# A change to a kernel

A Trainium2 kernel in raw Bass. Each change is traced through the code before it is run; then its result is given, and at the end why.

## The inputs

From the reference program:

~~~python
kernel_name = 'mk_perceiver_d1_seqx_r2_0635d6'
~~~

The reference program's inputs, by name, type and shape:

~~~text
x: float32 [32, 32, 1024]
ctx_512: float32 [32, 257, 256]
L0_xattn_Wq: float32 [1024, 1024]
L0_xattn_Wkv_expand: float32 [2048, 256]
L0_xattn_Wout: float32 [1024, 1024]
L0_attn_nu_log: float32 [128]
L0_attn_theta_log: float32 [128]
L0_attn_B_re: float32 [128, 1024]
L0_attn_B_im: float32 [128, 1024]
L0_attn_C_re: float32 [1024, 128]
L0_attn_C_im: float32 [1024, 128]
L0_attn_D: float32 [1024]
L0_ffn_in_gamma: float32 [1024]
L0_ffn_in_beta: float32 [1024]
L0_ffn_agg_w: float32 [1024, 1024]
L0_ffn_agg_b: float32 [1024]
L0_ffn_pn_gamma: float32 [1024]
L0_ffn_pn_beta: float32 [1024]
L0_ffn_d1_w: float32 [1024, 4096]
L0_ffn_d1_b: float32 [4096]
L0_ffn_d2_w: float32 [4096, 1024]
L0_ffn_d2_b: float32 [1024]
L0_ffn_bc_w: float32 [1024, 1024]
L0_ffn_bc_b: float32 [1024]
L0_ffn_gate_w: float32 [1024, 1024]
L0_ffn_gate_b: float32 [1024]
L0_ffn_out_gamma: float32 [1024]
L0_ffn_out_beta: float32 [1024]
~~~

## The kernel

This version passes the check below. Parts that the changes do not touch are left out, as marked.

~~~python
from contextlib import ExitStack
import concourse.bass as bass
from concourse import mybir
F32 = mybir.dt.float32
I32 = mybir.dt.int32
ALU = mybir.AluOpType
ACT = mybir.ActivationFunctionType
AX = mybir.AxisListType
P = 128
BANK = 512
TWO_PI = 6.283185307179586
MASKED = -1.0e38
LN_EPS = 1e-5
FFN_EPS = 1e-6
class Count:
    def __init__(self, sem):
        self.sem, self.n, self.term = sem, 0, 0
    def one(self, instruction, by=1):
        instruction.then_inc(self.sem, by)
        self.n += by
        return self.term + self.n
    def enter(self, turn, per_turn):
        self.start, self.per_turn, self.term = self.n, per_turn, turn * per_turn
    def leave(self, turns):
        assert self.n - self.start == self.per_turn, (self.n - self.start, self.per_turn)
        self.n, self.term = self.start + turns * self.per_turn, 0
def build(nc, x, xT, ctxT_d, wkT_d, wvT_d, wqT_d, woT_d, bT_d, cT_d, nu_log, theta_log, Dskip,
          in_gamma, in_beta, agg_w, agg_b, pn_gamma, pn_beta, d1_w, d1_b, d2_w, d2_b,
          bc_w, bc_b, gate_w, gate_b, out_gamma, out_beta, out):
    NB, SQ, D = x.shape
    L = 256
    HEADS = 16
    HD = D // HEADS
    KD, KL = D // P, L // P
    BT = P // SQ
    G = NB // BT
    TG = G // 2
    NST = nu_log.shape[0]
    HID = 4 * D
    NJ = 4
    W4 = D // NJ
    H4 = HID // NJ
    STEPS = 4
    assert SQ == 32 and P == NST and L == 2 * P and W4 == 256 and H4 == 2 * BANK and TG * P == BANK
    x_t = x.rearrange("b s d -> (b s) d").rearrange("(g p) d -> g p d", p=P)
    out_t = out.rearrange("b s d -> (b s) d").rearrange("(g p) d -> g p d", p=P)
    with ExitStack() as ctx:
        mem = ctx.enter_context(nc.sbuf_tensor("mem", [P, 53200], F32))
        ps = ctx.enter_context(nc.psum_tensor("ps", [P, 8 * BANK], F32))
        top = [0]
        def take(cols, at=None):
            lo = top[0] if at is None else at
            if at is None:
                top[0] += cols
            assert lo + cols <= 53200, lo + cols
            return mem[:, lo:lo + cols]
        def shaped(ap, **dims):
            return ap.rearrange("p (" + " ".join(dims) + ") -> p " + " ".join(dims), **dims)
        SLOT = 2 * D
        R_WQ = 0
        R_WKV = KD * D
        R_O = R_WKV + KL * 2 * D
        R_WO = R_O + G * D
        R_BC = R_WO + KD * D
        R_T = R_BC + 4 * D
# ... lines 66 to 78 left out
        R_U = R_T + 8 * D
# ... lines 80 to 83 left out
        QUAD, TOK = KD // 2, 2 * P
# ... lines 85 to 101 left out
        R_STATE = top[0]
        state = [shaped(take(2 * BT * 48), c=2, b=BT, t=48) for _ in range(2)]
        stmp = shaped(take(2 * P), c=2, b=BT, t=SQ)
        R_H = top[0]
        hT = shaped(take(2 * P), c=2, b=BT, t=SQ)
        R_SKIP = top[0]
# ... lines 108 to 140 left out
        ones = take(P)
        causal = take(SQ)
        group_mask = take(NJ)
        small = take(176)
        mvz = shaped(take(2 * G), g=G, c=2)
        zscale = take(G)
        zshift = take(G)
        mv8 = shaped(take(2 * G), g=G, c=2)
        veps8 = take(G)
        rs8 = take(G)
        power8 = take(G)
        tT = shaped(take(2 * P), c=2, m=P)
        ring = [take(SLOT, R_T + (1 + i) * SLOT) for i in range(3)]
        resident = [take(SLOT, R_WKV + i * SLOT) for i in range(2)] + [take(SLOT, R_O + i * SLOT) for i in range(4)] \
            + [take(SLOT, R_WO + i * SLOT) for i in range(4)] \
            + [take(SLOT, R_BC), take(SLOT, R_U + 6 * D), take(SLOT, R_BC + SLOT), take(SLOT, R_U + 2 * D)]
        bc_slot = resident[0:2] + resident[6:8]
        RING, RES = len(ring), len(resident)
        assert R_STATE + 2 * 2 * BT * 48 + 2 * P == R_U + 8 * D
        D1P = 2 * KD
        D2P = HID // P // 2
        PIECES = D1P + D2P
        assert (PIECES - RES) % RING == 0
        s6 = shaped(small[:, 0:12], a=2, c=6)
        mv = small[:, 12:14]
        veps = small[:, 14:15]
        rstd = small[:, 15:16]
        power = small[:, 16:17]
        mx = small[:, 17:33]
        rs = small[:, 33:49]
        ri = small[:, 49:65]
        ssm = small[:, 65:85]
        apow = shaped(small[:, 85:100], l=5, c=3)
        gam = small[:, 100:101]
        s6x = shaped(small[:, 160:172], a=2, c=6)
        mvx = small[:, 172:174]
        s6f = small[:, 101:107]
        s24 = shaped(small[:, 107:131], j=NJ, c=6)
        ssmk = small[:, 131:133]
        powers8 = small[:, 133:141]
        half = small[:, 141:142]
        scratch = small[:, 142:143]
        vz = small[:, 144:152]
        t_sum = [small[:, 152 + e:153 + e] for e in range(2)]
        t_nm = [small[:, 154 + e:155 + e] for e in range(2)]
        t_ssd = [small[:, 156 + e:157 + e] for e in range(2)]
        t_rs = [small[:, 158 + e:159 + e] for e in range(2)]
        x2_d = nc.dram_tensor("x2_spill", [G, P, D], F32, kind="Internal").ap()
        gate_d = nc.dram_tensor("gate_spill", [G, P, D], F32, kind="Internal").ap()
        def bank(i, cols=BANK):
            return ps[:, i * BANK:i * BANK + cols]
        TA, TB = bank(0), bank(1)
        def sem(name):
            return ctx.enter_context(nc.semaphore(name))
        const_ready = sem("const_ready")
        warm_ready = sem("warm_ready")
        ssm_in = sem("ssm_in")
        gam_ready = sem("gam_ready")
        ssm_pool = sem("ssm_pool")
        ssm_act = sem("ssm_act")
        ssm_arg = sem("ssm_arg")
        dve_chain = sem("dve_chain")
        pool_chain = sem("pool_chain")
        ctx_in = [sem(f"ctx_in{g}") for g in range(2)]
        wk_in = [sem(f"wk_in{h}") for h in range(4)]
        wv_in = sem("wv_in")
        xs_in = [sem(f"xs_in{g}") for g in range(2)]
        xT_in = [sem(f"xT_in{g}") for g in range(2)]
        wq_in = [sem(f"wq_in{q}") for q in range(4)]
        wo_in = sem("wo_in")
        b_in, c_in = sem("b_in"), sem("c_in")
        c_negated = sem("c_negated")
        state_zero = sem("state_zero")
        mean_diag, mean_full, xc_ready = sem("mean_diag"), sem("mean_full"), sem("xc_ready")
        v8_ready, rs_ready = sem("v8_ready"), sem("rs_ready")
        proj_full, proj_evac = sem("proj_full"), sem("proj_evac")
        wq_sums, x_sums = sem("wq_sums"), sem("x_sums")
        q_full, q_read = sem("q_full"), sem("q_read")
        first_copied = sem("first_copied")
        probs_zero = sem("probs_zero")
        x_loaded = sem("x_loaded")
        dskip_loaded = sem("dskip_loaded")
        a_full, a_free = sem("a_full"), sem("a_free")
        b_full, b_free = sem("b_full"), sem("b_free")
        var_ready = sem("var_ready")
        rstd_ready = sem("rstd_ready")
        o_full, o_evac = sem("o_full"), sem("o_evac")
        s_full, s_read = sem("s_full"), sem("s_read")
        shifted_ready = sem("shifted_ready")
        exp_ready = sem("exp_ready")
        pT_ready = sem("pT_ready")
        y_full, y_read = sem("y_full"), sem("y_read")
        x1n_ready = sem("x1n_ready")
        xd_ready = sem("xd_ready")
        bu_full, bu_evac = sem("bu_full"), sem("bu_evac")
        h_ready = sem("h_ready")
        c_full, c_read = sem("c_full"), sem("c_read")
        par_loaded = sem("par_loaded")
        gbias_loaded, dbias_loaded = sem("gbias_loaded"), sem("dbias_loaded")
        gw_loaded = sem("gw_loaded")
        slot_in = [sem(f"slot_in{i}") for i in range(RING)]
        slot_used = sem("slot_used")
        res_wkv, res_o, res_wo = sem("res_wkv"), sem("res_o"), sem("res_wo")
        res_one = {r: sem(f"res_one{r}") for r in range(9, RES)}
        zv_ready, zr_ready = sem("zv_ready"), sem("zr_ready")
        st_in, st_full = sem("st_in"), sem("st_full")
        tn_ready = sem("tn_ready")
        z_ready = sem("z_ready")
        hsum_ready, hid_ready = sem("hsum_ready"), sem("hid_ready")
        g_full, g_read = sem("g_full"), sem("g_read")
        tanh_ready = sem("tanh_ready")
        x2_stored = sem("x2_stored")
        agg_loaded, agg_full = sem("agg_loaded"), sem("agg_full")
        old_loaded, zx_loaded = sem("old_loaded"), sem("zx_loaded")
        pick_ready, hl_ready, cl_full = sem("pick_ready"), sem("hl_ready"), sem("cl_full")
        bc_in, bc_full = [sem(f"bc_in{i}") for i in range(4)], sem("bc_full")
        gate_stored = sem("gate_stored")
        gate_in, x2_in = ([sem(f"{name}{i}") for i in range(G)] for name in ("gate_in", "x2_in"))
        gamma_ready = sem("gamma_ready")
        bc_ready = sem("bc_ready")
        tail_in = sem("tail_in")
        bb_full, bb_read = sem("bb_full"), sem("bb_read")
        sum_ready, nm_ready, ssd_ready, rs_done, c_ready = (sem(n) for n in ("sum_ready", "nm_ready", "ssd_ready", "rs_done", "c_ready"))
        xb_full = sem("xb_full")
        fin_ready = sem("fin_ready")
        xd_half, bzero = sem("xd_half"), sem("bzero")
        zshift_ready = sem("zshift_ready")
        passed_dve, passed_pe = sem("passed_dve"), sem("passed_pe")
        out_done = sem("out_done")
        block = ctx.enter_context(nc.Block())
        K0, V0, K1, V1, PROJ = 0, KD, 2 * KD, 3 * KD, 4 * KD
        NP = KD // 2
        P1, P6, P7, P5, P2, P4, P3 = range(1, 8)
        U2, U3, C22, U4, C11, C21, C12 = range(1, 8)
        Q_END = 7 * 2 * NP
        def q_bank(p, product):
            return bank((1, 2, 3, 0)[(7 * p + product - P1) % 4], TOK)
        def score_bank(t, e):
            if t < TG:
                return bank(4 + 2 * (t // 2) + e)[:, t % 2 * TOK:(t % 2 + 1) * TOK]
            return bank((4 if t == TG + 1 else 6) + e, TOK)
        RESIDENT_Q = [2, 4, 5, 8, 9, 12, 14, 16, 18, 20, 22, 24, 27, 29]
        STREAMED_Q = [q for q in range(PIECES) if q not in RESIDENT_Q]
        AGG = KD // 2
        OLD = G - 2
        FIRST = [8, 42, 66, 96, 123]
        GAPS = [(2, 0, 1)] + [(2, 2, 1)] * (STEPS - 1)
        HID_A, HID_B = 11, 18
        def gates_after(step, q):
            first = FIRST[step] + sum(GAPS[step])
            return first + (q + 1) * (FIRST[step + 1] - first) // PIECES
        def half_done(step, q):
            u = gates_after(step, q)
            return divmod(u // KD - 1, 2) if u % KD == 0 and u != gates_after(step, q - 1) else None
        def used_to(step, q):
            assert q in STREAMED_Q
            return AGG - 1 + step * len(STREAMED_Q) + STREAMED_Q.index(q) + 1
        def piece_source(q):
            return d1_w[q] if q < D1P else d2_w[q - D1P]
        def as_piece(slot, q):
            return shaped(slot, j=NJ, n=BANK) if q < D1P else shaped(slot, j=2, n=D)
        @block.sync
        def _(sp):
            sp.dma_start(ctxT[0], ctxT_d[0]).then_inc(ctx_in[0], 16)
            sp.dma_start(x_all[:, 0:TG, :], x_t[0:TG].rearrange("g p d -> p g d")).then_inc(xs_in[0], 16)
            sp.dma_start(wvT, wvT_d).then_inc(wv_in, 16)
            sp.dma_start(xcT[0], xT[0]).then_inc(xT_in[0], 16)
            for q in range(2):
                sp.dma_start(wqT[:, q], wqT_d[q]).then_inc(wq_in[q], 16)
            sp.dma_start(x_all[:, TG:G, :], x_t[TG:G].rearrange("g p d -> p g d")).then_inc(xs_in[1], 16)
            for q in range(2, 4):
                sp.dma_start(wqT[:, q], wqT_d[q]).then_inc(wq_in[q], 16)
            sp.dma_start(xcT[1], xT[1]).then_inc(xT_in[1], 16)
            sp.dma_start(ctxT[1], ctxT_d[1]).then_inc(ctx_in[1], 16)
            for name, w in (("in_g", in_gamma), ("in_b", in_beta), ("agg_b", agg_b), ("pn_g", pn_gamma),
                            ("pn_b", pn_beta), ("d2_b", d2_b), ("bc_b", bc_b)):
                for j in range(NJ):
                    sp.dma_start(packed[name][32 * j:32 * j + 32, :],
                                 w[None, j * W4:(j + 1) * W4].broadcast_to([32, W4])).then_inc(par_loaded, 16)
            sp.wait_ge(q_full, Q_END)
            sp.dma_start(woT, woT_d).then_inc(wo_in, 16)
            sp.dma_start(bT, bT_d).then_inc(b_in, 16)
            sp.wait_ge(q_read, Q_END)
            sp.dma_start(dskip, Dskip[None, :].broadcast_to([P, D])).then_inc(dskip_loaded, 16)
            sp.wait_ge(proj_full, PROJ)
            sp.dma_start(cT, cT_d).then_inc(c_in, 16)
            def load_resident(r, signal):
                sp.dma_start(as_piece(resident[r], RESIDENT_Q[r]), piece_source(RESIDENT_Q[r])).then_inc(signal, 16)
            sp.wait_ge(s_full, G)
            sp.dma_start(x_in, x_t[0, :, :]).then_inc(x_loaded, 16)
            sp.dma_start(gate_bias, gate_b[None, :].broadcast_to([P, D])).then_inc(gbias_loaded, 16)
            sp.dma_start(shaped(ring[0], j=2, n=D), agg_w[0]).then_inc(slot_in[0], 16)
            def store_x2(g):
                sp.wait_ge(c_read, 2 * g + 3)
                sp.dma_start(x2_d[g, :, :], x2).then_inc(x2_stored, 16)
            def next_x(g):
                sp.wait_ge(y_read, 2 * g)
                sp.dma_start(x_in, x_t[g, :, :]).then_inc(x_loaded, 16)
            next_x(1)
            sp.wait_ge(o_full, 2 * G)
            for m in (1, 2):
                sp.dma_start(shaped(ring[m], j=2, n=D), agg_w[m]).then_inc(slot_in[m], 16)
            sp.dma_start(gw, gate_w).then_inc(gw_loaded, 16)
            for r in range(2):
                load_resident(r, res_wkv)
            for i in range(1, G // 2):
                next_x(2 * i)
                store_x2(2 * i - 2)
                next_x(2 * i + 1)
                store_x2(2 * i - 1)
                sp.wait_ge(y_full, 4 * i)
                load_resident(1 + i, res_o)
            sp.wait_ge(y_full, 2 * G)
            sp.dma_start(agg_last, agg_w[AGG - 1]).then_inc(agg_loaded, 16)
            load_resident(5, res_o)
            for r in (6, 7, 8):
                load_resident(r, res_wo)
            store_x2(G - 2)
            sp.wait_ge(xd_ready, G)
            for j in range(NJ):
                sp.dma_start(d1_bias[32 * j:32 * j + 32, :],
                             d1_b[None, j * H4:(j + 1) * H4].broadcast_to([32, H4])).then_inc(dbias_loaded, 16)
            sp.wait_ge(bu_full, G)
            load_resident(10, res_one[10])
            def load_bc(n):
                sp.dma_start(shaped(bc_slot[n], j=2, n=D), bc_w[n]).then_inc(bc_in[n], 16)
            m = AGG - 1
            for step in range(STEPS):
                for q in STREAMED_Q:
                    sp.wait_ge(slot_used, m - RING + 1)
                    sp.dma_start(as_piece(ring[m % RING], q), piece_source(q)).then_inc(slot_in[m % RING], 16)
                    m += 1
                    if step == 0 and q == 3:
                        sp.wait_ge(agg_full, 1)
                        load_resident(9, res_one[9])
                    if step == 0 and q == 15:
                        sp.wait_ge(h_ready, G)
                        load_resident(11, res_one[11])
                    if step == 0 and q == 7:
                        sp.wait_ge(c_full, 2 * G)
                        store_x2(G - 1)
                    if step == 0 and q == 21:
                        load_resident(12, res_one[12])
                    if step == 0 and q == 10:
                        sp.wait_ge(x2_stored, 16 * G)
                        sp.wait_ge(zv_ready, 2)
                        load_resident(13, res_one[13])
                    if step == STEPS - 1 and q == 10:
                        load_bc(0)
            for n in range(1, AGG):
                load_bc(n)
            sp.dma_start(t_gamma, out_gamma[None, :].broadcast_to([P, D])).then_inc(tail_in, 16)
            sp.dma_start(t_beta, out_beta[None, :].broadcast_to([P, D])).then_inc(tail_in, 16)
            def bring_back(t):
                if t < G - 1:
                    sp.wait_ge(gate_stored, 16 * (t + 2))
                    sp.dma_start(gate_back[:, t, :], gate_d[t, :, :]).then_inc(gate_in[t], 16)
                sp.dma_start(x_back[:, t, :], x2_d[t, :, :]).then_inc(x2_in[t], 16)
            for t in range(2):
                bring_back(t)
            sp.wait_ge(slot_used, used_to(STEPS - 1, PIECES - 1))
            for t in range(2, 4):
                bring_back(t)
            sp.wait_ge(bc_full, 1)
            for t in range(4, G):
                bring_back(t)
            for t in range(G):
                sp.wait_ge(fin_ready, 2 * t + 2)
                sp.dma_start(out_t[t, :, :], x_back[:, t, :]).then_inc(out_done, 16)
            sp.wait_ge(out_done, 16 * G)
        @block.gpsimd
        def _(pool):
            chain = Count(pool_chain)
            def then(instruction):
                pool.wait_ge(pool_chain, chain.one(instruction))
            def ones_where_zero(ap, base, pattern, fill=1.0):
                return nc.gpsimd.affine_select(out=ap, in_=ap, compare_op=ALU.not_equal, fill=fill, base=base,
                                               pattern=pattern, channel_multiplier=1)
            then(nc.gpsimd.memset(ident, 0.0))
            then(ones_where_zero(ident, 0, [[-1, P]]))
            then(nc.gpsimd.memset(power8, -0.5))
            nc.gpsimd.memset(ones, 1.0).then_inc(const_ready, 1)
            quad = shaped(probsT[:, 0, :], j=BT, k=SQ)
            then(nc.gpsimd.memset(quad, 0.0))
            then(nc.gpsimd.affine_select(out=quad, in_=quad, compare_op=ALU.is_ge, fill=MASKED, base=0,
                                         pattern=[[-SQ, BT], [-1, SQ]], channel_multiplier=1))
            for j in range(BT):
                then(nc.gpsimd.tensor_copy(causal[32 * j:32 * j + 32, :], quad[32 * j:32 * j + 32, j, :]))
            then(nc.gpsimd.memset(power, -0.5))
            then(nc.gpsimd.memset(powers8, -0.5))
            then(nc.gpsimd.memset(half, 0.5))
            nc.gpsimd.memset(group_mask, 0.0).then_inc(const_ready, 1)
            def power_of(dst, src, exponent):
                return nc.gpsimd.tensor_tensor(dst, src, exponent, ALU.pow)
            for g in range(2):
                tiles = slice(g * TG, (g + 1) * TG)
                pool.wait_ge(v8_ready, g + 1)
                power_of(rs8[:, tiles], veps8[:, tiles], power8[:, tiles]).then_inc(rs_ready, 1)
            pool.wait_ge(const_ready, 2)
# ... lines 440 to 449 left out
            def residual(g, xd=xd):
                pool.wait_ge(var_ready, g + 1)
                power_of(rstd, veps, power).then_inc(rstd_ready, 1)
                if xd is not xd_last and g:
                    pool.wait_ge(c_read, 2 * g + 1)
                if g == 0:
                    pool.wait_ge(dskip_loaded, 16)
                pool.wait_ge(x1n_ready, g + 1)
                nc.gpsimd.tensor_tensor(xd, x1n, dskip, ALU.mult).then_inc(xd_half, 1)
                pool.wait_ge(xd_half, g + 1)
                nc.gpsimd.tensor_tensor(xd, xd, x1, ALU.add).then_inc(xd_ready, 1)
# ... lines 461 to 473 left out
            def deviation(n):
                pool.wait_ge(var_ready, n)
                power_of(rstd, veps, power).then_inc(rstd_ready, 1)
# ... lines 477 to 496 left out
        def _(act):
            A = Count(a_free)
            def copy(dst, src):
                return nc.scalar.activation(dst, src, ACT.Copy)
            def bank_a(dst, src=None):
                act.wait_ge(a_full, A.term + A.n + 1)
                A.one(copy(dst, shaped(TA, k=4, n=P) if src is None else src))
            for h in range(4):
                act.dma_start(wkT[:, h], wkT_d[h]).then_inc(wk_in[h], 16)
            act.dma_start(ssm[:, 0:1], nu_log[:, None]).then_inc(ssm_in, 16)
            act.dma_start(ssm[:, 1:2], theta_log[:, None]).then_inc(ssm_in, 16)
            def projected(p, dst):
                act.wait_ge(proj_full, p + 1)
                copy(dst, bank(p % 3)).then_inc(proj_evac, 1)
            def keys(p):
                if p == K1:
                    act.wait_ge(s_full, TG)
                projected(p, kT[:, p % KD, :])
            def values(p):
                if p == V1:
                    act.wait_ge(o_full, 2 * TG)
                t, n = divmod(p % KD, 2)
                projected(p, v[:, t, n * BANK:(n + 1) * BANK])
            def first_product(p):
                act.wait_ge(q_full, 7 * p + P1)
                if p:
                    act.wait_ge(q_read, 7 * (p - 1) + C11)
                copy(q_first, q_bank(p, P1)).then_inc(first_copied, 1)
            def exponentials(t):
                act.wait_ge(shifted_ready, t + 1)
                if t % TG == 0:
                    act.wait_ge(rs_ready, t // TG + 1)
                nc.scalar.activation(soft[(t + 1) % 3], soft[(t + 1) % 3], ACT.Exp, scale=rs8[:, t:t + 1]).then_inc(exp_ready, 1)
            def attended(t):
                for n in range(2):
                    act.wait_ge(o_full, 2 * t + n + 1)
                    copy(oT[:, t, :, 64 * n:64 * n + 64], shaped(bank(4 + n), k=KD, t=64)).then_inc(o_evac, 1)
# ... lines 534 to 577 left out
            def bu(g):
                act.wait_ge(bu_full, g + 1)
                for c in range(2):
                    last = nc.scalar.activation(state[0][:, c, :, 16:16 + SQ],
                                                shaped(bank(6)[:, c * P:(c + 1) * P], b=BT, t=SQ),
                                                ACT.Copy, scale=gam)
                last.then_inc(bu_evac, 1)
# ... lines 585 to 596 left out
            def z_load(t, turned):
                act.wait_ge(b_full, turned)
                act.dma_start(zst, x2_d[t, :, :]).then_inc(zx_loaded, 16)
            def z_norm(t):
                act.wait_ge(zx_loaded, 16 * t + 16)
                act.wait_ge(zshift_ready, 1 if t < OLD else 2)
                nc.scalar.activation(zst, zst, ACT.Identity, scale=zscale[:, t:t + 1], bias=zshift[:, t:t + 1])\
                    .then_inc(z_ready, 1)
            def tanh(t, tile):
                act.wait_ge(g_read, 2 * t + 4)
                nc.scalar.activation(tile, tile, ACT.Tanh, scale=0.5).then_inc(tanh_ready, 1)
            def half_gate(step, q):
                t, n = half_done(step, q)
                if n == 0:
                    if t + 1 < G:
                        z_norm(t + 1)
                    return
                if t + 1 < G:
                    bank_a(zT[:, 0:4, :])
                if t + 2 < G:
                    z_load(t + 2, G + t + 2 + step + (1 if q >= HID_B else 0))
                tanh(t, gate_out)
                act.wait_ge(tanh_ready, t + 1)
                act.dma_start(gate_d[t, :, :], gate_out).then_inc(gate_stored, 16)
            def gelu(step, i):
                act.wait_ge(hsum_ready, 2 * step + i + 1)
                part = hid[:, i * BANK:(i + 1) * BANK]
                nc.scalar.activation(part, part, ACT.Gelu).then_inc(hid_ready, 1)
            def thought():
                bank_a(tT, shaped(TA[:, 0:2 * P], c=2, m=P))
# ... lines 627 to 662 left out
        def _(dve):
            chain = Count(dve_chain)
            B = Count(b_free)
            def then(instruction):
                dve.wait_ge(dve_chain, chain.one(instruction))
            def bank_b(dst, src=None):
                dve.wait_ge(b_full, B.term + B.n + 1)
                B.one(nc.vector.tensor_copy(dst, shaped(TB, k=4, n=P) if src is None else src))
            def settled():
                dve.sem_inc(passed_dve, 1)
            def norm(dst, src, n):
                dve.wait_ge(rstd_ready, n + 1)
                return nc.vector.tensor_scalar(dst, src, mv[:, 0:1], rstd, ALU.subtract, ALU.mult)
            col = [ssm[:, i:i + 1] for i in range(20)]
            ts, tt, stt = nc.vector.tensor_scalar, nc.vector.tensor_tensor, nc.vector.scalar_tensor_tensor
# ... lines 678 to 709 left out
            def tile_stats(t):
                if t % TG == 0:
                    dve.wait_ge(xs_in[t // TG], 16)
                for i in range(2):
                    ins = nc.vector.bn_stats(s6[:, i, :], x_all[:, t, i * BANK:(i + 1) * BANK])
                    chain.one(ins) if i == 0 else then(ins)
                settled()
                then(nc.vector.bn_aggr(mv8[:, t, :], s6))
            def mean_diagonals(g):
                tiles = slice(g * TG, (g + 1) * TG)
                ts(veps8[:, tiles], mv8[:, tiles, 1], LN_EPS, float(HD), ALU.add, ALU.mult).then_inc(v8_ready, 1)
                if g:
                    dve.wait_ge(mean_full, g)
                for t in range(TG):
                    last = ts(diag[:, t, :], ident, mv8[:, g * TG + t, 0:1], None, ALU.mult)
                last.then_inc(mean_diag, 1)
            def centre(g, ks):
                dve.wait_ge(mean_full, g + 1)
                dve.wait_ge(xT_in[g], 16)
                for k in ks:
                    tt(xcT[g][:, k, :], xcT[g][:, k, :], bank((3, 6)[g]), ALU.subtract).then_inc(xc_ready, 1)
            def wq_s12(p):
                w, (s1, s2, s4) = wqT[:, p], wq_sum[p]
                dve.wait_ge(wq_in[p], 16)
                tt(s1, w[:, lo, P:2 * P], w[:, hi, P:2 * P], ALU.add).then_inc(wq_sums, 1)
                dve.wait_ge(wq_sums, 4 * p + 1)
                tt(s2, s1, w[:, lo, 0:P], ALU.subtract).then_inc(wq_sums, 1)
            def wq_s34(p):
                w, (s1, s2, s4) = wqT[:, p], wq_sum[p]
                tt(w[:, lo, P:2 * P], w[:, lo, 0:P], w[:, lo, P:2 * P], ALU.subtract).then_inc(wq_sums, 1)
                dve.wait_ge(wq_sums, 4 * p + 2)
                tt(s4, w[:, hi, 0:P], s2, ALU.subtract).then_inc(wq_sums, 1)
            def x_t1(g):
                dve.wait_ge(xc_ready, KD * (g + 1))
                if g:
                    dve.wait_ge(q_full, 7 * (NP - 1) + P1)
                tt(x_sum[g][0], xcT[g][:, lo, late], xcT[g][:, lo, early], ALU.subtract).then_inc(x_sums, 1)
            def x_t2(g):
                dve.wait_ge(x_sums, 4 * g + 1)
                if g:
                    dve.wait_ge(q_full, 7 * (NP - 1) + P7)
                tt(x_sum[g][1], xcT[g][:, hi, late], x_sum[g][0], ALU.subtract).then_inc(x_sums, 1)
            def x_t3(g):
                tt(xcT[g][:, lo, late], xcT[g][:, hi, late], xcT[g][:, lo, late], ALU.subtract).then_inc(x_sums, 1)
            def x_t4(g):
                dve.wait_ge(x_sums, 4 * g + 2)
                if g:
                    dve.wait_ge(q_full, 7 * (NP - 1) + P2)
                tt(x_sum[g][2], xcT[g][:, hi, early], x_sum[g][1], ALU.subtract).then_inc(x_sums, 1)
            def u2(p):
                dve.wait_ge(first_copied, p + 1)
                dve.wait_ge(q_full, 7 * p + P6)
                if p:
                    dve.wait_ge(q_read, 7 * p)
                tt(q_u2, q_first, q_bank(p, P6), ALU.add).then_inc(q_read, 1)
            def u3(p):
                dve.wait_ge(q_full, 7 * p + P7)
                dve.wait_ge(q_read, 7 * p + U2)
                tt(q_u3, q_u2, q_bank(p, P7), ALU.add).then_inc(q_read, 1)
            def quarter22(p):
                dve.wait_ge(q_full, 7 * p + P5)
                dve.wait_ge(q_read, 7 * p + U3)
                tt(qT[:, NP + p % NP, late], q_u3, q_bank(p, P5), ALU.add).then_inc(q_read, 1)
            def u4(p):
                tt(q_u2, q_u2, q_bank(p, P5), ALU.add).then_inc(q_read, 1)
            def quarter11(p):
                dve.wait_ge(q_full, 7 * p + P2)
                tt(qT[:, p % NP, early], q_first, q_bank(p, P2), ALU.add).then_inc(q_read, 1)
            def quarter21(p):
                dve.wait_ge(q_full, 7 * p + P4)
                tt(qT[:, NP + p % NP, early], q_u3, q_bank(p, P4), ALU.add).then_inc(q_read, 1)
            def quarter12(p):
                dve.wait_ge(q_full, 7 * p + P3)
                dve.wait_ge(q_read, 7 * p + U4)
                tt(qT[:, p % NP, late], q_u2, q_bank(p, P3), ALU.add).then_inc(q_read, 1)
            def shifted(t):
                dve.wait_ge(s_full, t + 2 - t % 2 if t < TG else t + 1)
                sc = soft[(t + 1) % 3]
                if t >= 3:
                    dve.wait_ge(pT_ready, t - 2)
                mask = causal[:, None, :].broadcast_to([P, HEADS // 2, SQ])
                for e in range(2):
                    ins = tt(sc[:, e::2, :], shaped(score_bank(t, e), h=HEADS // 2, k=SQ), mask, ALU.add)
                    chain.one(ins) if e == 0 else ins.then_inc(s_read, 1)
                dve.wait_ge(s_read, t + 1)
                then(nc.vector.reduce_max(mx, sc, axis=AX.X))
                tt(sc, sc, mx[:, :, None].broadcast_to([P, HEADS, SQ]), ALU.subtract)\
                    .then_inc(shifted_ready, 1)
            def weights(t):
                sc = soft[(t + 1) % 3]
                dve.wait_ge(exp_ready, t + 1)
                then(nc.vector.reduce_sum(rs, sc, axis=AX.X))
                then(nc.vector.reciprocal(ri, rs))
                then(tt(sc, sc, ri[:, :, None].broadcast_to([P, HEADS, SQ]), ALU.mult))
            def turned_weights(t):
                sc = soft[(t + 1) % 3]
                if t == 0:
                    dve.wait_ge(probs_zero, 1)
                if t:
                    dve.wait_ge(o_full, 2 * t)
                for j in range(BT):
                    r = slice(32 * j, 32 * j + 32)
                    last = nc.vector.transpose(probsT[r, :, 32 * j:32 * j + SQ], sc[r].rearrange("p h k -> p (h k)"))
                last.then_inc(pT_ready, 1)
# ... lines 814 to 913 left out
            def residual(g, n):
# ... lines 915 to 924 left out
                if n == 0:
                    chain.one(ins)
                    return
                then(ins)
                settled()
# ... lines 930 to 933 left out
            def level(l):
                s, src, dst = 2 ** l, state[l % 2], state[(l + 1) % 2]
                a, b, nb = (apow[:, l, i:i + 1] for i in range(3))
                now, old = slice(16, 16 + SQ), slice(16 - s, 16 - s + SQ)
                to = dst[:, :, :, now] if l < 4 else hT
                then(stt(stmp.rearrange("p c b t -> p (c b) t"),
                         src.rearrange("p c b t -> p (c b) t")[:, :, old], a,
                         src.rearrange("p c b t -> p (c b) t")[:, :, now], ALU.mult, ALU.add))
                chain.one(stt(to[:, 0], src[:, 1, :, old], nb, stmp[:, 0], ALU.mult, ALU.add))
                ins = stt(to[:, 1], src[:, 0, :, old], b, stmp[:, 1], ALU.mult, ALU.add)
                then(ins) if l < 4 else ins.then_inc(h_ready, 1)
            def recurrence(g):
                dve.wait_ge(bu_evac, g + 2)
                for l in range(5):
                    level(l)
            def last_weights():
                nc.vector.memset(last_weight[:, 0, SQ - 1:SQ], 1.0)
                then(nc.vector.memset(last_weight[:, 1, SQ - 1:SQ], 0.0))
                for l in range(5):
                    s = 2 ** l
                    near, far = slice(SQ - s, SQ), slice(SQ - 2 * s, SQ - s)
                    a, b, nb = (apow[:, l, i:i + 1] for i in range(3))
                    re, im = last_weight[:, 0], last_weight[:, 1]
                    then(ts(last_weight[:, :, far], last_weight[:, :, near], a, None, ALU.mult))
                    chain.one(stt(re[:, far], im[:, near], nb, re[:, far], ALU.mult, ALU.add))
                    then(stt(im[:, far], re[:, near], b, im[:, far], ALU.mult, ALU.add))
            def last_state():
                dve.wait_ge(bu_evac, G + 1)
                u = state[0].rearrange("p c b t -> p (c b) t")[:, :, 16:16 + SQ]
                shape = [P, 2, 2 * BT, SQ]
                then(tt(last_product, u[:, None, :, :].broadcast_to(shape),
                        last_weight[:, :, None, :].broadcast_to(shape), ALU.mult))
                then(nc.vector.reduce_sum(last_sum.rearrange("p w c b -> p (w c b)"),
                                          last_product.rearrange("p w m t -> p (w m) t"), axis=AX.X))
                new = slice(NB - BT, NB)
                tt(h_last[:, 0, new], last_sum[:, 0, 0], last_sum[:, 1, 1], ALU.subtract).then_inc(hl_ready, 1)
                tt(h_last[:, 1, new], last_sum[:, 0, 1], last_sum[:, 1, 0], ALU.add).then_inc(hl_ready, 1)
            def add_half(g, n, xd, at):
                h = slice(n * BANK, (n + 1) * BANK)
                dve.wait_ge(c_full, 2 * g + n + 1)
                tt(x2[:, h], xd[:, h], bank(at + n), ALU.add).then_inc(c_read, 1)
            def state_stats(g):
                dve.wait_ge(c_read, 2 * g + 3)
                settled()
                for i in range(2):
                    ins = nc.vector.bn_stats(s6x[:, i, :], x2[:, i * BANK:(i + 1) * BANK])
                    chain.one(ins) if i == 0 else then(ins)
                settled()
                then(nc.vector.bn_aggr(mvx, s6x))
                chain.one(nc.vector.tensor_copy(mvz[:, g, :], mvx))
            def add_states(g, first):
                dve.wait_ge(xd_ready, g + 1)
                if not first:
                    dve.wait_ge(x2_stored, 16 * g)
                for n in range(2):
                    add_half(g, n, xd, 4)
                state_stats(g)
            def z_variances(lo, hi):
                dve.wait_ge(dve_chain, chain.n)
                ts(vz[:, lo:hi], mvz[:, lo:hi, 1], LN_EPS, None, ALU.add).then_inc(zv_ready, 1)
            def z_shifts(lo, hi, n):
                dve.wait_ge(zr_ready, n)
                then(tt(zshift[:, lo:hi], mvz[:, lo:hi, 0], zscale[:, lo:hi], ALU.mult))
                ts(zshift[:, lo:hi], zshift[:, lo:hi], -1.0, None, ALU.mult).then_inc(zshift_ready, 1)
# ... lines 998 to 1037 left out
            def row_stats(src, factor, eps):
                then(nc.vector.bn_stats(s6f, src))
                st_n.one(tt(s24, s6f[:, None, :].broadcast_to([P, NJ, 6]),
                            group_mask[:, :, None].broadcast_to([P, NJ, 6]), ALU.mult))
                dve.wait_ge(st_full, st_n.n)
                settled()
                then(nc.vector.bn_aggr(mv, bank(7)[:, 0:24]))
                ts(veps, mv[:, 1:2], factor, eps, ALU.mult, ALU.add).then_inc(var_ready, 1)
            def row_norm(src, gamma, beta, n):
                then(stt(tn, src, mv[:, 0:1], gamma, ALU.subtract, ALU.mult))
                dve.wait_ge(rstd_ready, n + 1)
                stt(tn, tn, rstd, beta, ALU.mult, ALU.add).then_inc(tn_ready, 1)
# ... lines 1050 to 1060 left out
            def gate_sum(t, n):
                h = slice(n * BANK, (n + 1) * BANK)
                to = gate_out if t < G - 1 else gate_back[:, t, :]
                dve.wait_ge(g_full, 2 * t + n + 1)
                if n == 0 and t < G - 1:
                    dve.wait_ge(gate_stored, 16 * t + 16)
                tt(to[:, h], bank(4 + n), gate_bias[:, h], ALU.add).then_inc(g_read, 1)
            def hidden_sum(step, i):
                h = slice(i * BANK, (i + 1) * BANK)
                dve.wait_ge(slot_used, used_to(step, (i + 1) * KD - 1))
                tt(hid[:, h], bank(2 + i), d1_bias[:, h], ALU.add).then_inc(hsum_ready, 1)
            def half_gate(step, q):
                t, n = half_done(step, q)
                gate_sum(t, n)
                if n and t + 1 < G:
                    bank_b(zT[:, 4:8, :])
            dve.wait_ge(gbias_loaded, 16)
# ... lines 1078 to 1111 left out
            def gated(t, n):
                h = slice(n * BANK, (n + 1) * BANK)
                if n == 0:
                    dve.wait_ge(gate_in[t], 16) if t < G - 1 else dve.wait_ge(tanh_ready, G)
                dve.wait_ge(bb_full, 2 * t + n + 1)
                stt(gate_back[:, t, h], gate_back[:, t, h], 1.0, bank(2 + 2 * (t % 2) + n), ALU.add, ALU.mult)\
                    .then_inc(bb_read, 1)
            def summed(t):
                dve.wait_ge(x2_in[t], 16)
                dve.wait_ge(bb_read, 2 * t + 2)
                if t >= 2:
                    dve.wait_ge(nm_ready, t - 1)
                stt(gate_back[:, t, :], x_back[:, t, :], zscale[:, t:t + 1], gate_back[:, t, :], ALU.mult, ALU.add,
                    accum_out=t_sum[t % 2]).then_inc(sum_ready, 1)
            def minus_mean(t):
                dve.wait_ge(sum_ready, t + 1)
                if t >= 2:
                    dve.wait_ge(ssd_ready, t - 1)
                    dve.wait_ge(c_ready, t - 1)
                ts(t_nm[t % 2], t_sum[t % 2], -1.0 / D, None, ALU.mult).then_inc(nm_ready, 1)
            def centred(t):
                dve.wait_ge(nm_ready, t + 1)
                if t >= 2:
                    dve.wait_ge(fin_ready, 2 * t - 2)
                stt(t_c[t % 2], gate_back[:, t, :], t_nm[t % 2], t_gamma, ALU.add, ALU.mult).then_inc(c_ready, 1)
            def finish(t):
                dve.wait_ge(rs_done, t + 1)
                dve.wait_ge(c_ready, t + 1)
                for n in range(2):
                    h = slice(n * BANK, (n + 1) * BANK)
                    dve.wait_ge(xb_full, 2 * t + n + 1)
                    stt(x_back[:, t, h], t_c[t % 2][:, h], t_rs[t % 2], bank((0, 6)[t % 2] + n), ALU.mult, ALU.add)\
                        .then_inc(fin_ready, 1)
# ... lines 1145 to 1161 left out
        def _(pe):
            A, B = Count(a_full), Count(b_full)
            def four(fulls, free, dst, blocks):
                if not (isinstance(fulls.term, int) and fulls.term + fulls.n == 0):
                    pe.wait_ge(free, fulls.term + fulls.n)
                for i, b in enumerate(blocks):
                    last = nc.tensor.transpose(dst[:, i * P:(i + 1) * P], b, ident)
                fulls.one(last)
            def bank_a(*blocks):
                four(A, a_free, TA, blocks)
            def bank_b(*blocks):
                four(B, b_free, TB, blocks)
            def cols(ap, *ks):
                return [ap[:, k * P:(k + 1) * P] for k in ks]
            def product(dst, lhsTs, rhss):
                for k, (l, r) in enumerate(zip(lhsTs, rhss)):
                    last = nc.tensor.matmul(dst, l, r, start=(k == 0), stop=(k == len(lhsTs) - 1))
                return last
            def free_bank(p):
                if p >= 3:
                    pe.wait_ge(proj_evac, p - 2)
            def keys(p):
                c, g = p % KD, p // K1
                if c % 2 == 0:
                    pe.wait_ge(wk_in[c // 2], 16)
                if c == 0:
                    pe.wait_ge(ctx_in[g], 16)
                free_bank(p)
                product(bank(p % 3), [wkT[:, c // 2, k, (c % 2) * P:(c % 2 + 1) * P] for k in range(KL)],
                        [ctxT[g][:, k, :] for k in range(KL)]).then_inc(proj_full, 1)
            def values(p):
                t, n = divmod(p % KD, 2)
                g = p // V1
                if p == V0:
                    pe.wait_ge(wv_in, 16)
                free_bank(p)
                product(bank(p % 3), [ctxT[g][:, k, t * P:(t + 1) * P] for k in range(KL)],
                        [wvT[:, k, n * BANK:(n + 1) * BANK] for k in range(KL)]).then_inc(proj_full, 1)
            def quarter_product(to, w, xs):
                for k in range(QUAD):
                    last = nc.tensor.matmul(to, w[:, k, :], xs[:, k, :], start=k == 0, stop=k == QUAD - 1)
                last.then_inc(q_full, 1)
            def q1(p):
                c, g = p % NP, p // NP
                if g == 0:
                    pe.wait_ge(wq_in[c], 16)
                if c == 0:
                    pe.wait_ge(xc_ready, KD * g + QUAD)
                pe.wait_ge(q_read, 7 * (p - 1) + U4) if p else pe.wait_ge(proj_evac, K1 - 2)
                quarter_product(q_bank(p, P1), wqT[:, c, lo, 0:P], xcT[g][:, lo, early])
            def q6(p):
                c, g = p % NP, p // NP
                pe.wait_ge(wq_sums, 4 * c + 2)
                pe.wait_ge(x_sums, 4 * g + 2)
                pe.wait_ge(q_read, 7 * (p - 1) + C11) if p else pe.wait_ge(proj_evac, K1 - 1)
                quarter_product(q_bank(p, P6), wq_sum[c][1], x_sum[g][1])
            def q7(p):
                c, g = p % NP, p // NP
                pe.wait_ge(wq_sums, 4 * c + 3)
                pe.wait_ge(x_sums, 4 * g + 3)
                if p:
                    pe.wait_ge(q_read, 7 * (p - 1) + C21)
                quarter_product(q_bank(p, P7), wqT[:, c, lo, P:2 * P], xcT[g][:, lo, late])
            def q5(p):
                c, g = p % NP, p // NP
                pe.wait_ge(q_read, 7 * (p - 1) + C12) if p else pe.wait_ge(proj_evac, K1)
                quarter_product(q_bank(p, P5), wq_sum[c][0], x_sum[g][0])
            def q2(p):
                c, g = p % NP, p // NP
                pe.wait_ge(first_copied, p + 1)
                quarter_product(q_bank(p, P2), wqT[:, c, hi, 0:P], xcT[g][:, hi, early])
            def q4(p):
                c, g = p % NP, p // NP
                pe.wait_ge(x_sums, 4 * g + 4)
                pe.wait_ge(q_read, 7 * p + U2)
                quarter_product(q_bank(p, P4), wqT[:, c, hi, P:2 * P], x_sum[g][2])
            def q3(p):
                c, g = p % NP, p // NP
                pe.wait_ge(wq_sums, 4 * c + 4)
                pe.wait_ge(q_read, 7 * p + U3)
                quarter_product(q_bank(p, P3), wq_sum[c][2], xcT[g][:, hi, late])
            def means(g):
                pe.wait_ge(mean_diag, g + 1)
                nc.tensor.matmul(bank((3, 6)[g]), ones, diag.rearrange("p t n -> p (t n)"), start=True, stop=True)\
                    .then_inc(mean_full, 1)
            def score(t, cs=range(KD)):
                for c in cs:
                    pe.wait_ge(q_read, 7 * (NP * (t // TG) + c % NP + 1))
                    if t >= TG:
                        pe.wait_ge(proj_evac, K1 + c + 1)
                    for e in range(2):
                        for j in range(BT):
                            r, q = slice(64 * e, 64 * e + HD), slice(t % TG * P + 32 * j, t % TG * P + 32 * j + SQ)
                            last = nc.tensor.matmul(score_bank(t, e)[32 * j:32 * j + SQ, c * SQ:(c + 1) * SQ],
                                                    qT[r, c, q], kT[r, c, q], start=True, stop=True)
                    if c == KD - 1:
                        last.then_inc(s_full, 1)
            def score_all(c):
                for t in range(TG):
                    score(t, [c])
            def weighted(t):
                pe.wait_ge(pT_ready, t + 1)
                pe.wait_ge(proj_evac, (V0 if t < TG else V1) + 2 * (t % TG) + 2)
                if t:
                    pe.wait_ge(o_evac, 2 * t)
# ... lines 1267 to 1289 left out
            def rest(p):
                q5(p)
                q2(p)
                q4(p)
                q3(p)
# ... lines 1295 to 1355 left out
            def project(g, n, ks=range(KD)):
                if n == 0 and ks[0] == 0:
                    pe.wait_ge(o_evac, 2 * g + 2)
                if g and ks[0] == 0:
                    pe.wait_ge(y_read, 2 * g - 1 + n)
                for k in ks:
                    last = nc.tensor.matmul(bank(2 + n), oT[:, g, k, :], woT[:, k, n * BANK:(n + 1) * BANK],
                                            start=(k == 0), stop=(k == KD - 1))
                if ks[-1] == KD - 1:
                    last.then_inc(y_full, 1)
# ... lines 1366 to 1406 left out
            def transpose_x1n(g):
                pe.wait_ge(x1n_ready, g + 1)
                bank_a(*cols(x1n, 0, 1, 2, 3))
                bank_b(*cols(x1n, 4, 5, 6, 7))
            def inputs(g):
                pe.wait_ge(bu_evac, g + 1)
                for c in range(2):
                    for k in range(KD):
                        if c == 0 and k == 0:
                            pe.wait_ge(a_free, A.n)
                        if c == 0 and k == 4:
                            pe.wait_ge(b_free, B.n)
                        last = nc.tensor.matmul(bank(6)[:, c * P:(c + 1) * P], bT[:, c, k, :], x1nT[:, k, :],
                                                start=(k == 0), stop=(k == KD - 1))
                last.then_inc(bu_full, 1)
            def outputs(g, first, at=4):
                pe.wait_ge(h_ready, g + 1)
                for n in range(2):
                    if not first:
                        pe.wait_ge(c_read, 2 * g + n)
                    product(bank(at + n), [hT[:, c].rearrange("p b t -> p (b t)") for c in range(2)],
                            [cT[:, c, n * BANK:(n + 1) * BANK] for c in range(2)]).then_inc(c_full, 1)
# ... lines 1429 to 1449 left out
            def z_transposes(t):
                pe.wait_ge(z_ready, t + 1)
                bank_a(*cols(zst, 0, 1, 2, 3))
                bank_b(*cols(zst, 4, 5, 6, 7))
                turned[t] = (A.n, B.n)
            def gates(count):
                for _ in range(count):
                    t, u = divmod(gate_next[0], 2 * KD)
                    n, k = divmod(u, KD)
                    gate_next[0] += 1
                    if u == 0:
# ... lines 1461 to 1468 left out
                    if k == KD - 1:
                        last.then_inc(g_full, 1)
                    if u == 2 * KD - 1 and t + 1 < G:
                        z_transposes(t + 1)
            def stats(n):
                pe.wait_ge(st_in, n)
                nc.tensor.matmul(bank(7)[:, 0:24], same_row, small[:, 107:131], start=True, stop=True)\
                    .then_inc(st_full, 1)
            def transposed_thought(n):
                pe.wait_ge(tn_ready, n)
                bank_a(*cols(tn, 0, 1))
                return A.n
            def streamed(m):
                pe.wait_ge(slot_in[m % RING], 16 * (m // RING + 1))
            def rows_product(n, chunks):
                for c in range(2):
                    k = 2 * n + c
                    for j in range(NJ):
                        last = nc.tensor.matmul(bank(6)[32 * j:32 * j + 32, 0:W4],
                                                tT[:, k % 2, 32 * (k // 2):32 * (k // 2) + 32],
                                                chunks[:, c, j * W4:(j + 1) * W4],
                                                start=(k == 0), stop=(k == KD - 1))
                return last
            def last_tokens():
                def rows(j):
                    return bank(6)[32 * j:32 * j + 32, 0:W4]
                pe.wait_ge(pick_ready, 1)
                pe.wait_ge(bu_evac, G + 1)
# ... lines 1497 to 1527 left out
            for step in range(STEPS):
# ... lines 1529 to 1536 left out
                for q in range(PIECES):
# ... lines 1538 to 1545 left out
                    if q in RESIDENT_Q:
                        if step == 0 and q in arrival:
                            pe.wait_ge(*arrival[q])
                        piece = as_piece(resident[RESIDENT_Q.index(q)], q)
                    else:
                        streamed(m)
                        piece = as_piece(ring[m % RING], q)
                        m += 1
                    if q < D1P:
                        i, k = divmod(q, KD)
                        if step == 0 and k == 0:
                            pe.wait_ge(c_read, 2 * G + i)
                        for j in range(NJ):
                            last = nc.tensor.matmul(bank(2 + i)[32 * j:32 * j + 32, :],
                                                    tT[:, k % 2, 32 * (k // 2):32 * (k // 2) + 32],
                                                    piece[:, j, :], start=(k == 0), stop=(k == KD - 1))
                    else:
                        c, jp = divmod(q - D1P, 2)
                        if c == 0 and jp == 0:
                            pe.wait_ge(a_free, first_half)
                        if c == H4 // P // 2 and jp == 0:
                            pe.wait_ge(b_free, second_half)
                        for jj in range(2):
                            j = 2 * jp + jj
                            for n in range(NJ):
                                last = nc.tensor.matmul(bank(6)[32 * n:32 * n + 32, 0:W4],
                                                        hidT[:, c, 32 * j:32 * j + 32],
                                                        piece[:, jj, n * W4:(n + 1) * W4],
                                                        start=(c == 0 and j == 0), stop=(q == PIECES - 1 and jj == 1))
                    if q not in RESIDENT_Q:
                        used.one(last)
                    gates(gates_after(step, q) - gates_after(step, q - 1))
            gates(2)
            turned_thought = transposed_thought(STEPS + 2)
# ... lines 1580 to 1588 left out
            def broadcast(t):
                for n in range(2):
                    if t >= 2:
                        pe.wait_ge(bb_read, 2 * t - 3 + n)
                    nc.tensor.matmul(bank(2 + 2 * (t % 2) + n), spread[:, t, :],
                                     bcast.rearrange("p j n -> p (j n)")[:, n * BANK:(n + 1) * BANK],
                                     start=True, stop=True).then_inc(bb_full, 1)
            def skipped(t):
                pe.wait_ge(x2_in[t], 16)
                for n in range(2):
                    h = slice(n * BANK, (n + 1) * BANK)
                    if t >= 2:
                        pe.wait_ge(fin_ready, 2 * t - 3 + n)
                    to = bank((0, 6)[t % 2] + n)
                    nc.tensor.matmul(to, ident, x_back[:, t, h], start=True, stop=False)
                    nc.tensor.matmul(to, ident, t_beta[:, h], start=False, stop=True).then_inc(xb_full, 1)
# ... lines 1605 to 1612 left out
_LAID = ["L0_attn_nu_log", "L0_attn_theta_log", "L0_attn_D",
# ... lines 1614 to 1616 left out
def kernel(**inputs):
# ... lines 1618 to 1626 left out
    def rows(w, *split):
        return w.reshape(-1, 128, *split)
    laid = {
        "x": x,
# ... lines 1631 to 1648 left out
    for name, a in laid.items():
        a = _np.ascontiguousarray(a)
        arrays[f"in_{name}_dram"] = a
        args.append(nc.dram_tensor(f"in_{name}_dram", a.shape, _mybir.dt.from_np(a.dtype), kind="ExternalInput").ap())
    args.append(nc.dram_tensor("out_0_dram", x.shape, _mybir.dt.float32, kind="ExternalOutput").ap())
    build(nc, *args)
    r = _run(nc, [arrays], core_ids=[0])
    return r.results[0]["out_0_dram"]
~~~

## The check

Each version is built for the chip and then run in the instruction-level simulator with its race detector on. The run must end, and the outputs must be finite and agree with the reference within bounds. A version can fail by a data race, a semaphore race, a deadlock, NaN or inf, wrong values, a read of memory that it has not written, or a refusal by the build. The simulator fills memory that was never written with NaN and refuses most reads of bytes that still belong to an earlier tile.

## Change 1, to the kernel above

~~~diff
--- before.py
+++ after.py
@@ -283,7 +283,7 @@
         STREAMED_Q = [q for q in range(PIECES) if q not in RESIDENT_Q]
         AGG = KD // 2
         OLD = G - 2
-        FIRST = [8, 42, 66, 96, 123]
+        FIRST = [8, 48, 72, 96, 123]
         GAPS = [(2, 0, 1)] + [(2, 2, 1)] * (STEPS - 1)
         HID_A, HID_B = 11, 18
         def gates_after(step, q):
@@ -291,7 +291,7 @@
             return first + (q + 1) * (FIRST[step + 1] - first) // PIECES
         def half_done(step, q):
             u = gates_after(step, q)
-            return divmod(u // KD - 1, 2) if u % KD == 0 and u != gates_after(step, q - 1) else None
+            return divmod(u // KD - 1, 2) if u // KD > gates_after(step, q - 1) // KD else None
         def used_to(step, q):
             assert q in STREAMED_Q
             return AGG - 1 + step * len(STREAMED_Q) + STREAMED_Q.index(q) + 1
~~~

### Trace

1. The hunks, in order.
- Hunk 1: `FIRST` becomes `[8, 48, 72, 96, 123]`. It moves gate units among pieces, touching PSUM banks 4 and 5, TA/TB, `zst`, `zT`, `g_full`, `g_read`, `a_*`, `b_*`, `z_ready`, `zx_loaded`.
- Hunk 2: `half_done` now tests a crossing of a multiple of KD instead of an exact landing. ACT and DVE use it to place their `half_gate` calls.

2. Constants: TG = 4, G = 8, KD = 8, PIECES = 32, with 16 units per tile and 128 in all. New ranges after the gaps: step 0 from 11 to 48, step 1 from 53 to 72, step 2 from 77 to 96, step 3 from 101 to 123 as before. The 37 units of step 0 put two units on q = 6, 12, 19, 25 and 31.

3. Does every half get exactly one `half_gate`?
- Step 0: q=4 u=16, q=11 u=24, q=18 u=32, q=25 u=41 (from 39), q=31 u=48.
- Step 1: q=5 u=56, q=18 u=64, q=31 u=72.
- Step 2: q=5 u=80, q=18 u=88, q=31 u=96.
- Step 3: q=4 u=104, q=15 u=112, q=27 u=120.

The old exact test would have missed 40. The new one gives 41//8 - 1 = 4, hence (2, 0), which is right. Gaps 48 to 53, 72 to 77 and 96 to 101 cross no multiple of 8. The halves run (0,1) to (7,0) once each; (0,0) and the final half lie outside this loop, as before.

4. Does the extra unit at q=25 of step 0 overrun a bank? Index 39 finishes bank 4 of tile 2 and fires `g_full`; index 40 starts half n=1 in bank 5. That bank's previous reader is `gate_sum(1, 1)`, placed at q=18, so its release does not depend on q=25's own `half_gate`. The exact PE wait is in the partly omitted `gates`, whose body is unchanged and works per unit.

5. Are the `z_load` counts, `G + t + 2 + step + (1 if q >= HID_B else 0)`, still exact? TB fills are 8 for `x1n`, one per z tile, one per step's second hidden half.
- Step 0, q=4, t=0: 10 = 8 + z0,z1.
- Step 0, q=18, t=1: 12 = 8 + 3 + 1.
- Step 0, q=31, t=2: 13 = 8 + 4 + 1.
- Step 1, q=18, t=3: 15 = 8 + 5 + 2.
- Step 2, q=5, t=4: 16 = 8 + 6 + 2.
- Step 2, q=31, t=5: 18 = 8 + 7 + 3.

Each wait therefore names the z(t+1) transposes, the last readers of `zst`. PE issues bank A's before bank B's, and the Trainium skill states that matmuls complete in program order. The overwrite of `zst` is covered.

6. New coincidence: a z turn at q=18 = HID_B, in steps 0 and 1. PE's `gates(...)` closes the iteration, and `q >= HID_B` counts the hidden turn first, so TB holds the hidden half and then z. Could DVE drain them reversed? The DVE loop is left out. The old schedule already had a full turn on q=11 = HID_A (step 2, u=80, tile 4), which exercised the matching ACT order; the DVE order at 18 is not shown. No printed line reverses it.

7. Does a turn at q=31 of step 0 block the next step? z3 is transposed there; gap unit 48 then needs `zT`, drained by `half_gate(0, 31)`, which needs nothing from PE beyond those transposes. z3 needs `z_ready` 4: `z_norm(3)` comes at q=25, after `z_load(3)` at q=18 and `zx_loaded` 64. Then `thought` takes the next TA fill. The old step 2 also reached 96 on q=31 with n=1, so the chain has the same order. No cycle appears.

8. At q=19 of step 0, indices 32 and 33 open tile 2 and need the drains from q=18. ACT may wait there for `gelu(0, 1)`, hence `hsum_ready` 2; that needs `slot_used` for q=15, incremented by `used.one(last)` before q=15's gates. No cycle.

9. `gate_out` reuse: `gate_sum(t, 0)` waits `gate_stored >= 16t+16`, and `tanh` waits `g_read >= 2t+4`; both go by tile, not by piece. `z_norm(6)` moves to step 2, q=18 and still waits `zshift_ready` 2; its variances are already required by the SP at step 0, q=10 (`zv_ready` 2). `slot_used` counts pieces and is untouched. No operand changes shape or engine.

10. Weighing: counts, halves and drains agree in each step. The riskiest new access is the TB drain at q=18, where hidden and z turns meet; the end-of-iteration `gates` fixes the PE order and the `q >= HID_B` term counts the hidden turn first, with the DVE side unseen. The forecast is a pass.

Verdict before the run: it passes the check (chance of passing: 83 in 100).

### Result

The version passed the check. It also gave the right result on a Trainium2 chip.

## Why change 1 passed

A near version failed with a data race:

~~~text
RaceCondition: Single-core race (core 0)
WRITE(mem) without proper synchronization with prior op READ(mem) that updates gate_stored to 48, but this WRITE only waited on gate_stored >= 32. The prior op is SDMA packets on HWDGE queue of Activation (qActDynamicHW) engines 0,1,2,3,4,5,6,7,8,9,10,11,12,13,14,15 (#15 on engine 0).
Prior Instruction I-822 : ACT DMACopy wait:S[tanh_ready]>=2 out=[dt.float32@gate_spill_set+131072:[[1024, 128], [1, 1024]]] in=[dt.float32@mem_set+46080:[[53200, 128], [1, 1024]]] queue=qActDynamicHW mode=Copy oob_is_err=True cce_op=AluOpType.bypass single_packet=False ant_dge_precooked=True  update:S[gate_stored]+=16
[cut]
~~~

From that version to this one:

~~~diff
--- before.py
+++ after.py
@@ -292,5 +292,5 @@
         def half_done(step, q):
             u = gates_after(step, q)
-            return divmod(u // KD - 1, 2) if u % KD == 0 and u != gates_after(step, q - 1) else None
+            return divmod(u // KD - 1, 2) if u // KD > gates_after(step, q - 1) // KD else None
         def used_to(step, q):
             assert q in STREAMED_Q
~~~

With the new `FIRST`, step 0 has 37 units over 32 pieces, so some pieces take two. At q=25 the count goes from 39 to 41 and passes the multiple 40 without landing on it. The test `u // KD > gates_after(step, q - 1) // KD` still returns (2, 0) there, so every half from (0, 1) to (7, 0) gets one `half_gate`.

The near version has the same schedule but the exact test `u % KD == 0`. 41 % 8 is 1, so half (2, 0) was never emitted. `gate_sum(2, 0)` is where `dve.wait_ge(gate_stored, 16 * t + 16)` stands, with `n == 0` as its condition; for t=2 it asks for 48. The message says the write waited only on `gate_stored >= 32` against a store that raises it to 48. That store waits on `tanh_ready` 2 and writes at offset 131072 = 128 × 1024, so it is tile 1's copy of `gate_out`. The write is cut off; likely it is `gate_sum(2, 1)`, which carries no such wait.

The rule comes from the code: the release of `gate_out` rides only on the n=0 call, so each half must be detected. The message confirms it. The skipped call also held `z_norm(3)`; what that would have done later is not run.

The trace in hindsight. Step 3 decided it: the crossing at q=25 is recounted correctly as 39 to 41, and "The old exact test would have missed 40" is what the near version's run shows. Step 9 names the `gate_stored` wait, without tying it to a missed half. Steps 4 to 8 lean on left-out lines, chiefly the bodies of `gates`, the DVE loop and the places of the hidden turns; step 6 says its DVE drain order is unseen. The pass settles that doubt for the simulator, and the right result on the chip agrees.

To carry over. When a schedule constant changes so that one iteration can advance a counter by two, check every test for an exact multiple of that counter, and list the waits that would vanish with a skipped call.
